# A change to a kernel

A Trainium2 kernel in raw Bass. Each change is traced through the code before it is run; then its result is given, and at the end why.

## The inputs

The reference program's inputs, by name, type and shape:

~~~text
L0_attn_x: float32 [4, 1024, 128]
L0_attn_qkv_w: float32 [128, 384]
L0_attn_qkv_b: float32 [384]
L0_attn_out_w: float32 [128, 128]
L0_attn_out_b: float32 [128]
L0_ffn_router_w: float32 [8, 128]
L0_ffn_rg: float32 [8, 128, 512]
L0_ffn_ru: float32 [8, 128, 512]
L0_ffn_rd: float32 [8, 512, 128]
L0_ffn_sg: float32 [128, 1024]
L0_ffn_su: float32 [128, 1024]
L0_ffn_sd: float32 [1024, 128]
L1_attn_ln_gamma: float32 [128]
L1_attn_ln_beta: float32 [128]
L1_attn_Wq: float32 [128, 128]
L1_attn_bq: float32 [128]
L1_attn_Wk: float32 [128, 128]
L1_attn_bk: float32 [128]
L1_attn_Wv: float32 [128, 128]
L1_attn_bv: float32 [128]
L1_attn_Wo: float32 [128, 128]
L1_attn_bo: float32 [128]
L1_attn_mu: float32 [1, 1, 1, 1]
L1_ffn_wqkv: float32 [2, 128, 1536]
L1_ffn_q_scale: float32 [2, 64]
L1_ffn_k_scale: float32 [2, 64]
L1_ffn_wo: float32 [2, 512, 128]
L1_ffn_ln_g: float32 [2, 128]
L1_ffn_ln_b: float32 [2, 128]
L1_ffn_w1: float32 [2, 128, 682]
L1_ffn_b1: float32 [2, 682]
L1_ffn_w2: float32 [2, 341, 128]
L1_ffn_b2: float32 [2, 128]
L2_attn_g: float32 [1]
L2_attn_uv_w: float32 [640, 128]
L2_attn_gamma: float32 [2, 128]
L2_attn_beta: float32 [2, 128]
L2_attn_w_rel: float32 [255]
L2_attn_o_w: float32 [128, 256]
L2_attn_res_scale: float32 [128]
L2_ffn_router_w: float32 [8, 128]
L2_ffn_wg: float32 [8, 128, 512]
L2_ffn_wu: float32 [8, 128, 512]
L2_ffn_wd: float32 [8, 512, 128]
L3_attn_Wq: float32 [128, 128]
L3_attn_Wk: float32 [128, 128]
L3_attn_Wv: float32 [128, 128]
L3_attn_Wb: float32 [16, 128]
L3_attn_Wo: float32 [128, 128]
L3_attn_conv_q: float32 [128, 4]
L3_attn_conv_k: float32 [128, 4]
L3_attn_conv_v: float32 [128, 4]
L3_attn_o_norm_w: float32 [8]
L3_ffn_W1: float32 [128, 512]
L3_ffn_b1: float32 [512]
L3_ffn_quantum_phases: float32 [512]
L3_ffn_quantum_weights_real: float32 [512]
L3_ffn_quantum_weights_imag: float32 [512]
L3_ffn_W2: float32 [512, 128]
L3_ffn_b2: float32 [128]
~~~

## The kernel

This version passes the check below. Parts that the changes do not touch are left out, as marked.

~~~python
from contextlib import ExitStack
import numpy as np
import concourse.bass as bass
from concourse import mybir
F32 = mybir.dt.float32
BF16 = mybir.dt.bfloat16
I32 = mybir.dt.int32
ALU = mybir.AluOpType
ACT = mybir.ActivationFunctionType
AX = mybir.AxisListType.X
NT = 4096
NC = 32
NB = 4
T = 1024
# ... lines 15 to 21 left out
    def up(self, key=None, by=1):
        self.n += by
        self.at[key] = self.n
        return self.sem, by
class Rehearsal:
    def then_inc(self, sem, by):
        return self
# ... lines 29 to 36 left out
    def wait_ge(self, signal, key=LAST):
        if key is LAST:
            count = signal.n
        else:
            count = signal.at[key] if self.real else signal.at.get(key, 0)
        if self.met.get(signal, 0) < count:
            self.met[signal] = count
            if self.real:
                self.op.wait_ge(signal.sem, count)
class Banks:
    def __init__(self):
        self.of, self.until = {}, {}
    def take(self, e, bank, key, *until):
        for signal, event in self.until.get(bank, ()):
            e.wait_ge(signal, event)
        self.until[bank] = until
        self.of[key] = bank
        return bank
class Ring:
    def __init__(self, *banks):
        self.b, self.i = banks, 0
    def next(self):
        b = self.b[self.i % len(self.b)]
        self.i += 1
        return b
# ... lines 62 to 65 left out
    def sig(self, name):
        if name not in self.signals:
            self.signals[name] = Signal(self.ctx.enter_context(self.nc.semaphore(name)))
        return self.signals[name]
    def sb(self, shape, dt=F32, c=None):
        self.n += 1
        return (c or self.ctx).enter_context(self.nc.sbuf_tensor(f"t{self.n}", shape, dt))
# ... lines 73 to 75 left out
    def stage(self, pe=None, act=None, dve=None, pool=None, sp=None, keep=()):
# ... lines 77 to 108 left out
def program(nc, a, out):
    ctx = ExitStack()
    with ctx:
        core = Core(nc, ctx)
        sb, dram, stage, sig = core.sb, core.dram, core.stage, core.sig
        PS = ctx.enter_context(nc.psum_tensor("PS", [128, 8, 512], F32))
        PM, PV, SC = sig("pe_products"), sig("pe_weighted"), sig("pe_scores")
        AC, PW = sig("act_done"), sig("act_weights")
        DV, DG = sig("dve_done"), sig("dve_gated")
        PO = sig("pool_done")
        LD = sig("loaded")
        X = sb([128, NC, 128])
        ident = sb([128, 128])
        XN = sb([128, NC, 128])
        XT = sb([128, NT])
        stats = sb([128, NC, 6])
# ... lines 125 to 127 left out
        ring_s = sb([128, 128])
        def take(e, bank, key, *until):
            return core.banks.take(e, bank, key, *until)
        def bank(key):
            return core.banks.of[key]
        def bc3(v, n=NC, f=128):
            return v.unsqueeze(1).broadcast_to([128, n, f])
        def rows4(b):
            return PS[:, b, :].rearrange("p (c f) -> p c f", c=4)
        def chunk4(t, j):
            return t[:, 4 * j:4 * j + 4, :]
# ... lines 139 to 163 left out
        def turn_pe(e, src, tag, ring, wait, evac, n=NC):
# ... lines 165 to 180 left out
        def turn_dve_scaled(e, dst, tag, scale, bias, n=NC):
# ... lines 182 to 189 left out
        def norm_stage(src, dst, eps, tag, turned=None, load=None, scale=None, bias=None, counted=False,
                       pool=None, also_sp=None):
            def sp(e):
                load(e)
            def pe(e):
                if load:
                    e.wait_ge(LD, "x")
                def wait(j):
                    e.wait_ge(DV, (tag, 4 * j + 2))
                    e.wait_ge(AC, (tag, 4 * j + 3))
                turn_pe(e, dst, tag, Ring(*range(8)), wait, only_dve if scale is not None else alternate)
            def act(e):
                norm_act(e, src, dst, tag)
                if turned is not None and scale is None:
                    turn_act(e, turned, tag)
            def dve(e):
                if load:
                    e.wait_ge(LD, "x")
                norm_dve(e, src, dst, eps, tag, counted)
                if turned is None:
                    return
                if scale is None:
                    turn_dve(e, turned, tag)
                else:
                    turn_dve_scaled(e, turned, tag, scale, bias)
            stage(pe=pe if turned is not None else None, act=act, dve=dve, sp=sp if load else also_sp,
                  pool=pool)
        def attention(first, wq, wk, wv, bq, bk, bvb, wo, extra, load, row, mix=None, also=None):
            with ExitStack() as c:
# ... lines 219 to 261 left out
                PVB, MISC = 6, 7
# ... lines 263 to 549 left out
                    def then():
                        e.wait_ge(DV)
                        return e.op
# ... lines 553 to 691 left out
                            e.op.tensor_tensor(xo, rows4(bank((what, *i))), xo, ALU.add).then_inc(*DV.up(("proj", b, j)))
# ... lines 693 to 696 left out
                    def then():
                        e.wait_ge(PO)
                        return e.op
# ... lines 700 to 712 left out
                            e.op.tensor_tensor(X[:], X[:], bc3(row[:]), ALU.add).then_inc(*PO.up("bias"))
# ... lines 714 to 800 left out
        RT, GZ, SH = sig("route_in"), sig("zeros_out"), sig("shared_in")
# ... lines 802 to 909 left out
                def then():
                    e.wait_ge(DV)
                    return e.op
# ... lines 913 to 1078 left out
                    def order():
                        for x in range(3):
                            yield "fetch", x
                        yield "flip", 0
                        for x in range(8):
                            if x < 7:
                                yield "flip", x + 1
                            yield "up", x
                            if x:
                                yield "down", x - 1
                            if x + 3 < 8:
                                yield "fetch", x + 3
                        yield "down", 7
# ... lines 1092 to 1182 left out
                def order():
                    yield "route", 0, 0
                    for j in range(8):
                        for f in range(nf):
                            yield "up", j, f
                            i = nf * j + f
                            if i % 2 and i < 24:
                                yield ("sums" if i in (7, 11) else "route"), j, f
                        if j:
                            yield "down", j - 1, 0
                    yield "down", 7, 0
# ... lines 1194 to 1219 left out
                def act(e):
                    mix.route_act(e)
                    for what, j, f in order():
                        if what == "up":
                            i = nf * j + f
                            e.wait_ge(PM, ("g", j, f))
                            if i > 3:
                                e.wait_ge(DV, ((i - 4) // nf, (i - 4) % nf))
                            e.op.activation(SG[i % 4][:], PS[:, bank(("g", j, f)), :], ACT.Silu).then_inc(
                                *AC.up((j, f)))
                def dve(e):
                    steps = mix.route_dve(e)
                    for what, j, f in order():
                        if what == "route":
                            next(steps, None)
                        elif what == "up":
                            e.wait_ge(PM, ("u", j, f))
                            e.wait_ge(AC, (j, f))
                            if j > 1:
                                e.wait_ge(PM, ("d", j - 2))
                            e.op.tensor_tensor(H[j % 2][:, f, :], SG[(nf * j + f) % 4][:],
                                               PS[:, bank(("u", j, f)), :], ALU.mult).then_inc(*DV.up((j, f)))
                        elif what == "down":
                            e.wait_ge(PM, ("d", j))
                            xo = chunk4(X, j)
                            e.op.tensor_tensor(xo, rows4(bank(("d", j))), xo, ALU.add).then_inc(*DV.up(("x", j)))
# ... lines 1246 to 1253 left out
                def pe(e):
                    def wait(j):
                        e.wait_ge(DV, ("xa", 4 * j + 2))
                        e.wait_ge(AC, ("xa", 4 * j + 3))
                    turn_pe(e, XA, "xa", Ring(*range(8)), wait, only_dve)
                def act(e):
                    e.wait_ge(DV, "var")
                    e.op.activation(rs[:], rs[:], ACT.Sqrt).then_inc(*AC.up("root"))
                    e.wait_ge(DV, "var2")
                    e.op.activation(r2[:], r2[:], ACT.Sqrt).then_inc(*AC.up("root2"))
                    e.wait_ge(DV, "nm2")
                    for ch in range(1, NC, 2):
                        e.op.activation(XA[:, ch, :], X[:, ch, :], ACT.Identity, bias=n2[:, ch:ch + 1],
                                        scale=r2[:, ch:ch + 1]).then_inc(*AC.up(("xa", ch)))
                def dve(e):
                    def then():
                        e.wait_ge(DV)
                        return e.op
# ... lines 1272 to 1306 left out
        def local_layers(ahead):
# ... lines 1308 to 1312 left out
            with ExitStack() as c0:
# ... lines 1314 to 1569 left out
                            def then():
                                e.wait_ge(DV)
                                return e.op
# ... lines 1573 to 1682 left out
                def local_ffn(l):
                    with ExitStack() as c:
# ... lines 1685 to 1704 left out
                        def sp(e):
                            e.op.dma_start(wqkv[:], a["L1_ffn_wqkv"][1]).then_inc(*W1.up("w", 16))
                            load_wo(e, 1)
# ... lines 1708 to 1739 left out
                        def act(e):
# ... lines 1741 to 1744 left out
                            for what, j, k in order():
# ... lines 1746 to 1755 left out
                                elif what == "up":
# ... lines 1757 to 1760 left out
                                    e.op.activation(SG[k][0:n, :], PS[0:n, bank(("g", j, k)), :], ACT.Gelu,
                                                    bias=b1[0:n, 3 + k:4 + k]).then_inc(*AC.up((j, k)))
# ... lines 1763 to 1820 left out
                                e.op.tensor_tensor(to, to, bc3(b2[:], 4), ALU.add).then_inc(*PO.up(("rest", j)))
# ... lines 1822 to 1825 left out
        def layer_two():
            sc = 128.0 ** -0.5
            with ExitStack() as c:
# ... lines 1829 to 1840 left out
                with ExitStack() as c1:
                    XS = sb([128, NC, 128], c=c1)
                    sv, cc = sb([128, NC], c=c1), sb([128, NC], c=c1)
                    def sp(e):
                        e.op.dma_start(gg[:], a["L2_attn_g"].unsqueeze(0).broadcast_to([128, 1])).then_inc(
                            *LD.up("g", 16))
                        mix.consts(e)
                        for t, src in ((w, a["L2w"]), (gam, a["L2g"]), (rope, a["rope2"].rearrange("k p t -> p k t")),
                                       (w254, a["L2_attn_w_rel"][254:255].unsqueeze(0).broadcast_to([128, 1])),
                                       (wr, a["L2r2"]), (ow, a["L2o"]),
                                       (res, a["L2_attn_res_scale"].unsqueeze(0).broadcast_to([128, 128]))):
                            e.op.dma_start(t[:], src).then_inc(*GC.up("w", 16))
                    def pe(e):
                        ring = Ring(*range(8))
                        def rows(tag):
                            def wait(j):
                                e.wait_ge(DV, (tag, 4 * j + 2))
                                e.wait_ge(AC, (tag, 4 * j + 3))
                            return wait
                        turn_pe(e, XN, "xn", ring, rows("xn"), alternate)
                        turn_pe(e, XS, "xs", ring, rows("xs"), alternate)
                    def act(e):
                        e.wait_ge(DV, "var")
                        e.op.activation(rs[:], rs[:], ACT.Sqrt).then_inc(*AC.up("root"))
                        e.op.activation(sv[:], mv[:, :, 1], ACT.Sqrt).then_inc(*AC.up("spread"))
                        e.wait_ge(DV, "nm")
                        for ch in range(1, NC, 2):
                            e.op.activation(XN[:, ch, :], X[:, ch, :], ACT.Identity, bias=nm[:, ch:ch + 1],
                                            scale=rs[:, ch:ch + 1]).then_inc(*AC.up(("xn", ch)))
                        turn_act(e, XT, "xn")
                        e.wait_ge(DV, "cc")
                        for ch in range(1, NC, 2):
                            e.wait_ge(AC, ("xn", ch))
                            e.op.activation(XS[:, ch, :], XN[:, ch, :], ACT.Copy, scale=cc[:, ch:ch + 1]).then_inc(
                                *AC.up(("xs", ch)))
                        turn_act(e, XST, "xs")
                    def dve(e):
                        def then():
                            e.wait_ge(DV)
                            return e.op
# ... lines 1881 to 1904 left out
                def unit(bs):
                    route = bs[0] == 0
                    last = bs[-1]
                    with ExitStack() as c1:
# ... lines 1909 to 1920 left out
                        def order():
# ... lines 1922 to 1960 left out
                        def sp(e):
                            if route:
                                mix.zeros(e)
                                for x in range(mix.slots):
                                    mix.weights(e, x)
                        def pool(e):
                            if route:
# ... lines 1968 to 1971 left out
                                for j in range(NC // 4):
                                    e.wait_ge(PO)
                                    e.op.tensor_tensor(XR[:], chunk4(XN, j), bc3(res[:], 4), ALU.mult).then_inc(
                                        *PO.up())
                                    e.wait_ge(PO)
                                    e.op.tensor_tensor(chunk4(X, j), chunk4(X, j), XR[:], ALU.add).then_inc(
# ... lines 1978 to 1986 left out
                        def pe(e):
                            ring = Ring(0, 1, 2) if route else Ring(0, 1, 2, 3)
# ... lines 1989 to 1992 left out
                            for what, b, jb in order():
# ... lines 1994 to 1996 left out
                                elif what in ("base", "u"):
                                    for x, q in enumerate((0, 128) if what == "u" else (512, 640)):
                                        for hf in range(2):
                                            bk = take(e, ring.next(), (what, b, x, hf), (AC, (what, b, x, hf)))
# ... lines 2001 to 2003 left out
                                elif what == "v":
                                    for j in range(8):
                                        bk = take(e, ring.next(), ("v", b, j), (AC, ("v", b, j)))
                                        e.op.matmul(PS[:, bk, 0:256], XST[:, t0 + 128 * j:t0 + 128 * j + 128],
                                                    w[:, 256:512], start=True, stop=True).then_inc(*PM.up(("v", b, j)))
                                elif what == "score":
                                    e.wait_ge(DV, ("turned", b, 1))
                                    for hf in range(2):
                                        edge = jb < 2 and hf
                                        bk = take(e, ring.next(), ("s", b, jb, hf),
# ... lines 2014 to 2028 left out
                                elif what == "out":
                                    for j in range(2):
                                        bk = take(e, ring.next(), ("out", b, j), (DV, ("x", b, j)))
                                        e.wait_ge(DV, ("o", b, 1))
                                        for q in range(4):
                                            cs = slice((4 * j + q) * 128, (4 * j + q + 1) * 128)
# ... lines 2035 to 2038 left out
                        def act(e):
                            for what, b, jb in order():
                                if what in ("base", "u"):
                                    if what == "u" and b > bs[0]:
                                        e.wait_ge(DV, ("o", b - 1, 1))
                                    if what == "base" and b > bs[0]:
                                        e.wait_ge(DV, ("turned", b - 1, 1))
# ... lines 2046 to 2061 left out
                                elif what == "score":
# ... lines 2063 to 2066 left out
                                    for hf in range(2):
# ... lines 2068 to 2071 left out
                                        else:
                                            e.wait_ge(PM, ("s", b, jb, hf))
                                            t = e.op.activation(o, PS[:, bank(("s", b, jb, hf)), :], ACT.Relu,
                                                                scale=sc, bias=w254[:, 0:1])
# ... lines 2076 to 2078 left out
                        def dve(e):
                            def then():
                                e.wait_ge(DV)
                                return e.op
# ... lines 2083 to 2086 left out
                            for what, b, jb in order():
# ... lines 2088 to 2120 left out
                                elif what == "out":
                                    if route:
                                        e.wait_ge(PO, ("res", 2 * b + 1))
                                    for j in range(2):
                                        e.wait_ge(PM, ("out", b, j))
                                        xo = X[:, 8 * b + 4 * j:8 * b + 4 * j + 4, :]
                                        then().tensor_tensor(xo, rows4(bank(("out", b, j))), xo, ALU.add).then_inc(
# ... lines 2128 to 2137 left out
        def delta_net(ffn):
            C = 4
            NG = T // C
            G = 8
            NGR = NG // G
            HALF = NG // 2
            with ExitStack() as c:
                KL = sb([128, 8, C, NG], c=c)
# ... lines 2146 to 2148 left out
                XNf = XN[:].rearrange("p c f -> p (c f)")
# ... lines 2150 to 2156 left out
                with ExitStack() as c1:
                    cv = sb([128, 3, 4], c=c1)
                    wb = sb([128, 32], c=c1)
# ... lines 2160 to 2174 left out
                    GI, BI, KI, QI = sig("gram_in"), sig("beta_in"), sig("k_root_in"), sig("q_square_in")
# ... lines 2176 to 2188 left out
                    def sp(e):
# ... lines 2190 to 2211 left out
                        e.wait_ge(PO, "bias")
# ... lines 2213 to 2216 left out
                    def pe(e):
                        e.wait_ge(DV, "diagonals")
                        e.wait_ge(AC, "diagonals")
# ... lines 2220 to 2239 left out
                        for n, (k, b) in enumerate(work):
                            bk = 2 * (n % 2)
# ... lines 2242 to 2267 left out
                    def act(e):
                        e.wait_ge(CW)
                        for k in range(3):
                            for j in (1, 3):
                                e.op.activation(DG[:, k, j, :], ident[:], ACT.Copy, scale=cv[:, k, j:j + 1]).then_inc(
                                    *AC.up("diagonals"))
                        ffn.theta_act(e)
                        for n, (k, b) in enumerate(work):
# ... lines 2276 to 2287 left out
                            if k == 1:
                                e.wait_ge(AC, ("silu", n))
                                e.op.activation(XNf[:, T * b:T * b + T], SP[:, n % 3, :], ACT.Square).then_inc(
# ... lines 2291 to 2314 left out
                    def dve(e):
                        def then():
                            e.wait_ge(DV)
                            return e.op
# ... lines 2319 to 2324 left out
                        e.op.memset(wb[:], 0.0).then_inc(*DV.up())
                        e.wait_ge(CW)
                        for k in range(3):
                            for j in (0, 2):
                                e.op.tensor_scalar(DG[:, k, j, :], ident[:], cv[:, k, j:j + 1], None, ALU.mult
                                                   ).then_inc(*DV.up("diagonals"))
                        then().tensor_copy(wb[:, 0:16], w[:, 512:528]).then_inc(*DV.up())
# ... lines 2332 to 2391 left out
                    stage(pe=pe, act=act, dve=dve, pool=ffn.bias_pool, sp=sp)
                PP = sb([128, 128], c=c)
                KS = [BL[:, 256 * i:256 * i + 256].rearrange("p (n d c) -> p n d c", n=G, d=8) for i in range(2)]
                NS = [BL[:, 512 + 256 * i:768 + 256 * i].rearrange("p (n c d) -> p n c d", n=G, c=C) for i in range(2)]
                UP = [sb([128, G, 4, C, 9], c=c) for _ in range(2)]
                SO = [sb([128, 4, C, G], c=c) for _ in range(2)]
                ON = sb([128, 4, T // 2], c=c)
                OF = sb([128, NB, T // 2], c=c)
                RS = RK[:].rearrange("p (c n) -> p c n", c=C)
# ... lines 2401 to 2406 stand in the diff
                    return PS[:, x // 2, 160 * (x % 2):160 * (x % 2) + 160].rearrange("p (m d c) -> p m d c", m=4, d=8)
# ... lines 2408 to 2416 stand in the diff
                def brought(e, x, m):
                    for b in range(NB):
# ... lines 2419 to 2434 stand in the diff
                                            stop=m == 3)
                        t.then_inc(*PM.up(("ss", g)))
# ... lines 2437 to 2446 stand in the diff
                            lo = tokens(x).start + 128 * q
# ... lines 2448 to 2459 stand in the diff
                        for b in range(NB):
                            proj(x, b)
                def act(e):
                    def lay(g):
                        i, ns = g % 2, slice(G * g, G * g + G)
                        if g > 1:
                            e.wait_ge(DV, ("stepped", G * (g - 1) - 1))
# ... lines 2467 to 2470 left out
                        e.op.copy(KS[i][:], KL[:, :, :, ns].rearrange("p d c n -> p n d c")).then_inc(
                            *AC.up(("k", g)))
                    def square(g):
                        e.wait_ge(PO if g < NGR - 1 else DV, ("o", g))
                        if g > 1:
                            e.wait_ge(PM, ("ss", g - 2))
                        e.op.activation(SO[g % 2][:], WV[:, 8:12, :, G * g:G * g + G], ACT.Square).then_inc(
                            *AC.up(("square", g)))
                    def root(x):
# ... lines 2480 to 2492 stand in the diff
                            if g > 1:
# ... lines 2494 to 2499 stand in the diff
                    square(NGR - 1)
                    root(2)
                    e.wait_ge(DV, ("out", 2))
                    brought(e, 2, 1)
                def outputs(e, g, then, S):
                    ns = slice(G * g, G * g + G)
                    sh = SHs[g % 2].rearrange("p (n x c) -> p n x c", n=G, c=C + 1)
                    to = TO.rearrange("p (m n c d) -> p m n c d", m=4, n=G, c=C)
# ... lines 2508 to 2520 left out
                def dve(e):
                    def then():
                        e.wait_ge(DV)
                        return e.op
                    for lo in (0, 64):
                        e.op.tensor_tensor(PP[:, lo:lo + 64], ident[:, 0:64], ident[:, 64:128], ALU.add).then_inc(
                            *DV.up("pairs"))
                    e.op.memset(state(0)[:, :, :, C], 0.0).then_inc(*DV.up())
                    def mean(x):
                        lo, hi = PIECES[x]
                        e.wait_ge(QI)
                        e.wait_ge(PM, ("ss", hi // G - 1))
# ... lines 2533 to 2535 left out
                        ).then_inc(*DV.up(("mean", x)))
# ... lines 2537 to 2539 left out
                        then().reciprocal(rs_, rs_).then_inc(*DV.up(("recip", x)))
                    def normed(x):
# ... lines 2542 to 2547 stand in the diff
                            *DV.up(("out", x)))
                    def add(x, b):
# ... lines 2550 to 2557 stand in the diff
                        st = state(n)
                        un = PS[:, n % 8 // 2, 320 + 16 * (n % 2):336 + 16 * (n % 2)]
                        if n == G:
                            e.wait_ge(OW)
                            e.op.tensor_scalar(wo[:], wo[:], nw[:, 0:1], None, ALU.mult).then_inc(*DV.up("wo"))
                        for what, x, b in when.get(g, ()) if s == 0 else ():
                            if what == "mean":
                                mean(x)
                            elif what == "root":
                                root(x)
                            elif what == "out":
# ... lines 2569 to 2574 stand in the diff
                                             NS[i][:, s].unsqueeze(1).broadcast_to([128, 4, C, 8]),
                                             ALU.mult).then_inc(*DV.up())
                        e.wait_ge(AC, ("v", g))
# ... lines 2578 to 2593 left out
                    e.wait_ge(AC, ("kept", 2 * NGR - 1))
                    e.wait_ge(PO, ("o", NGR - 2))
                    outputs(e, NGR - 1, then, DV)
# ... lines 2597 to 2607 stand in the diff
                        return e.op
                    e.wait_ge(QI)
                    for g in range(NGR - 1):
                        e.wait_ge(AC, ("kept", 2 * g + 1))
                        outputs(e, g, then, PO)
                stage(pe=pe, act=act, dve=dve, pool=pool, sp=sp)
        class LastFfn:
            MAGIC = 12582912.0
            PI = 3.1415925
            TURN = 1 / (2 * np.pi)
            def __init__(self, c):
                self.w1 = sb([128, 512], c=c)
                self.w2 = sb([128, 4, 128], c=c)
                self.b2 = None
                (self.b1, self.th, self.wr, self.wi, self.z, self.n0, self.s_, self.co, self.A, self.wb) = [
                    sb([128, 4], c=c) for _ in range(10)]
                self.FW = sig("sine_in")
            def load(self, e):
                e.op.dma_start(self.b2, a["L3_ffn_b2"].unsqueeze(0).broadcast_to([128, 128])).then_inc(
                    *self.FW.up("w", 16))
                for t, name in ((self.b1, "b1"), (self.th, "quantum_phases"), (self.wr, "quantum_weights_real"),
                                (self.wi, "quantum_weights_imag")):
                    e.op.dma_start(t[:], a["L3_ffn_" + name].rearrange("(k p) -> p k", k=4),
                                   allow_slow_non_contiguous=True).then_inc(*self.FW.up("w", 16))
                e.op.dma_start(self.w1[:], a["L3_ffn_W1"]).then_inc(*self.FW.up("w", 16))
                e.op.dma_start(self.w2[:], a["L3_ffn_W2"].rearrange("(k p) f -> p k f", p=128)).then_inc(
                    *self.FW.up("w", 16))
            def bias_pool(self, e):
                e.wait_ge(self.FW)
                for j in range(NB):
                    xo = X[:, 8 * j:8 * j + 8, :]
                    e.wait_ge(DV, ("products", j))
                    e.op.tensor_tensor(xo, xo, bc3(self.b2, 8), ALU.add).then_inc(*PO.up("bias"))
            def theta_act(self, e):
                s_, co, z = self.s_, self.co, self.z
                e.wait_ge(DV, "z")
                e.op.activation(s_[:], z[:], ACT.Sin).then_inc(*AC.up())
                e.op.activation(co[:], z[:], ACT.Abs).then_inc(*AC.up("abs"))
                e.wait_ge(DV, "quarter")
                e.op.activation(co[:], co[:], ACT.Sin).then_inc(*AC.up("cos"))
            def theta_dve(self, e):
                MAGIC, PI, TURN = self.MAGIC, self.PI, self.TURN
                b1, th, wr, wi, z, n0, s_, co, A, wb = (self.b1, self.th, self.wr, self.wi, self.z, self.n0, self.s_,
                                                        self.co, self.A, self.wb)
                C1 = 6.28125
                C2 = float(np.float32(np.round((2 * np.pi - C1) * 2 ** 20) / 2 ** 20))
                C3 = float(np.float32(2 * np.pi - C1 - C2))
                def then():
                    e.wait_ge(DV)
                    return e.op
                e.wait_ge(self.FW)
                e.op.tensor_copy(z[:], th[:]).then_inc(*DV.up())
                then().tensor_scalar(n0[:], z[:], TURN, MAGIC, ALU.mult, ALU.add).then_inc(*DV.up())
                then().tensor_scalar(n0[:], n0[:], MAGIC, None, ALU.subtract).then_inc(*DV.up())
# ... lines 2662 to 2665 left out
                then().scalar_tensor_tensor(out=wb[:], in0=b1[:], scalar=0.1, in1=z[:], op0=ALU.mult,
                                            op1=ALU.add).then_inc(*DV.up())
                then().tensor_scalar(wb[:], wb[:], TURN, None, ALU.mult).then_inc(*DV.up("turn"))
                e.wait_ge(AC, "abs")
                e.op.tensor_scalar(co[:], co[:], -1.0, float(np.pi / 2), ALU.mult, ALU.add).then_inc(
                    *DV.up("quarter"))
                e.wait_ge(AC, "cos")
                e.op.tensor_tensor(co[:], co[:], wr[:], ALU.mult).then_inc(*DV.up())
                then().tensor_tensor(s_[:], s_[:], wi[:], ALU.mult).then_inc(*DV.up())
# ... lines 2675 to 2772 stand in the diff
            cs_ = sb([128, 2, T], c=c)
            bv = sb([128, 128], c=c)
            wo = sb([128, 128], c=c)
            row = sb([128, 128], c=c)
            with ExitStack() as c1:
                mix = Mixture(c, c1, "L0_ffn_", ("rg", "ru", "rd"), "L0r", False, 8)
                sg, su, sd = sb([128, 1024], c=c1), sb([128, 1024], c=c1), sb([128, 8, 128], c=c1)
                def load_x(e):
                    e.op.dma_start(X[:], a["L0_attn_x"].rearrange("b (c p) f -> p (b c) f", p=128)).then_inc(
                        *LD.up("x", 16))
                    e.op.dma_start(ident[:], a["ident"]).then_inc(*LD.up("x", 16))
# ... lines 2784 to 2788 left out
                norm_stage(X, XN, 1e-5, "n0", XT, load_x, pool=mix.zero_pool)
# ... lines 2790 to 2798 left out
                def add_row(e):
                    e.wait_ge(LD)
                    e.op.tensor_tensor(X[:], X[:], bc3(row[:]), ALU.add).then_inc(*PO.up())
# ... lines 2802 to 2805 left out
        with ExitStack() as c0:
            ahead = LocalLoads(c0)
            with ExitStack() as c:
# ... lines 2809 to 2821 left out
                def first_norm(e):
                    for ch in range(NC):
                        e.op.tensor_scalar(XN[:, ch, :], X[:, ch, :], rs[:, ch:ch + 1], nm[:, ch:ch + 1], ALU.mult,
# ... lines 2825 to 2827 left out
                          (nmu[:, 0:1], gb[:, 4:5], mup), None, row, also=first_norm)
            local_layers(ahead)
        layer_two()
# ... lines 2831 to 2837 stand in the diff
    c = {}
    c["ident"] = _np.eye(128, dtype=f)
    c["ones"] = _np.ones((128, 128), f)
# ... lines 2841 to 2845 left out
    co, si = _np.cos(ang).astype(f).T, _np.sin(ang).astype(f).T
# ... lines 2847 to 2857 left out
    co, si = _np.cos(ang), _np.sin(ang)
# ... lines 2859 to 2873 left out
def _layouts(a):
# ... lines 2875 to 2880 left out
    bq, bk = b[0:128], b[128:256]
# ... lines 2882 to 2918 left out
~~~

## The check

Each version is built for the chip and then run in the instruction-level simulator with its race detector on. The run must end, and the outputs must be finite and agree with the reference within bounds. A version can fail by a data race, a semaphore race, a deadlock, NaN or inf, wrong values, a read of memory that it has not written, or a refusal by the build. The simulator fills memory that was never written with NaN and refuses most reads of bytes that still belong to an earlier tile.

## Change 1, to the kernel above

~~~diff
--- before.py
+++ after.py
@@ -2401,6 +2401,21 @@
                 SHs = [XNf[:, i * G * 160:(i + 1) * G * 160] for i in range(2)]
                 TO = XNf[:, 2 * G * 160:2 * G * 160 + G * 128]
                 OIN = [sig(f"delta_in{i}") for i in range(3)]
+                STORE = sig("stored")
+                MAGIC, TURN, FW = ffn.MAGIC, ffn.TURN, ffn.FW
+                w1, w2, b1, A, wb = ffn.w1, ffn.w2, ffn.b1, ffn.A, ffn.wb
+                RT, ST = sb([128, 512], c=c), XNf[:, 2 * G * 160 + G * 128:NT]
+                DC, DA = ring_s, stats[:].rearrange("p c s -> p (c s)")[:, 0:128]
+                wbs, MG = sb([128, 4], c=c), sb([128, 2], c=c)
+                HID, REST = 6, 7
+                NEAR = 1 - 2e-6
+                def hidden_rows(j, k):
+                    if j < 5:
+                        t = (ON[:].rearrange("p m n -> p (m n)"), OF[:].rearrange("p m n -> p (m n)"))[j % 2]
+                        return t[:, 512 * k:512 * k + 512].rearrange("p (q n) -> p q n", q=4)
+                    return KL[:, 4 * (j % 2) + k, :, 0:128]
+                def down_bank(j):
+                    return 5 if j < 4 else 4 if j < 7 else 0
                 ss = [PS[:, 4 + h, :].rearrange("p (c n) -> p c n", c=C) for h in range(2)]
                 def state(n):
                     x = n % 8
@@ -2408,9 +2423,12 @@
                 PIECES = ((0, HALF), (HALF, HALF + 96), (HALF + 96, NG))
                 when = {19: [("mean", 0, 0)], 20: [("root", 0, 0)], 21: [("out", 0, 0)], 30: [("mean", 1, 0)],
                         31: [("root", 1, 0), ("out", 1, 0)]}
-                for b in range(NB):
-                    when.setdefault(23 + b, []).append(("proj", 0, b))
-                    when.setdefault(24 + b, []).append(("add", 0, b))
+                for b, g in enumerate((22, 23, 25, 26)):
+                    when.setdefault(g, []).append(("proj", 0, b))
+                    when.setdefault(g + 1, []).append(("add", 0, b))
+                for j in range(7):
+                    when.setdefault(4 * j + 4, []).append(("down", 0, j))
+                    when.setdefault(4 * j + 5, []).append(("whole", 0, j))
                 def tokens(x):
                     lo, hi = PIECES[x]
                     return slice(lo % HALF * C, lo % HALF * C + (hi - lo) * C)
@@ -2419,16 +2437,61 @@
                         e.op.dma_start(OF[64 * m:64 * m + 64, b, tokens(x)], ON[halves(b, m), :, tokens(x)]).then_inc(
                             *OIN[x].up("in", 16))
                 def sp(e):
+                    xo = out.rearrange("b (c p) f -> p (b c) f", p=128)
                     for x in range(3):
                         e.wait_ge(DV, ("out", x))
                         if x == 1:
                             e.wait_ge(PM, ("proj", 0, NB - 1))
                         for m in range(1 if x == 2 else 2):
                             brought(e, x, m)
+                        if x == 0:
+                            for b in range(NB):
+                                e.wait_ge(DV, ("x", 0, b))
+                                e.wait_ge(DV, ("whole", 2 * b))
+                                e.op.dma_start(chunk4(xo, 2 * b), chunk4(X, 2 * b)).then_inc(*STORE.up("out", 16))
+                    for b in range(NB):
+                        e.wait_ge(DV, ("x", 1, b))
+                        cs = slice(8 * b + 4, 8 * b + 7)
+                        e.op.dma_start(xo[:, cs, :], X[:, cs, :]).then_inc(*STORE.up("out", 16))
+                    e.wait_ge(DV, "x")
+                    for b in range(NB):
+                        cs = slice(8 * b + 7, 8 * b + 8)
+                        e.op.dma_start(xo[:, cs, :], X[:, cs, :]).then_inc(*STORE.up("out", 16))
+                    e.wait_ge(STORE, "out")
                 def pe(e):
                     e.wait_ge(DV, "pairs")
+                    e.wait_ge(FW)
+                    def product(i, b, stop):
+                        j, k = i // 4, i % 4
+                        return e.op.matmul(PS[:, b, :], w1[:, 128 * k:128 * k + 128], XT[:, 512 * j:512 * j + 512],
+                                           start=True, stop=stop)
+                    def hidden(i):
+                        take(e, REST, ("h", i), (AC, ("turned", i)))
+                        product(i, REST, True).then_inc(*PM.up(("h", i)))
+                    def rest(i):
+                        take(e, REST, ("r", i), (AC, ("sin", i)))
+                        product(i, REST, False)
+                        e.wait_ge(AC, ("turns", i))
+                        e.op.matmul(PS[:, REST, :], DC[:], RT[:], start=False, stop=True).then_inc(*PM.up(("r", i)))
+                    def full(i):
+                        take(e, HID, ("full", i), (AC, ("relu", i)))
+                        product(i, HID, False)
+                        e.wait_ge(AC, ("sin", i))
+                        e.op.matmul(PS[:, HID, :], DA, ST, start=False, stop=True).then_inc(*PM.up(("full", i)))
+                    def down(j):
+                        b = take(e, down_bank(j), ("d", j), (DV, ("whole", j)))
+                        if j == 4:
+                            e.wait_ge(DV, ("mean", 0))
+                        e.wait_ge(AC, ("relu", 4 * j + 3))
+                        for q in range(4):
+                            for k in range(4):
+                                t = e.op.matmul(PS[:, b, q * 128:(q + 1) * 128], hidden_rows(j, k)[:, q, :],
+                                                w2[:, k, :], start=k == 0, stop=k == 3)
+                        t.then_inc(*PM.up(("d", j)))
                     def sums(g):
                         e.wait_ge(AC, ("square", g))
+                        if g == NGR // 2:
+                            e.wait_ge(DV, ("whole", 3))
                         x = G * g % HALF
                         for m in range(4):
                             t = e.op.matmul(ss[g // (NGR // 2)][:, :, x:x + G], PP[:], SO[g % 2][:, m], start=m == 0,
@@ -2437,10 +2500,12 @@
                     def proj(x, b):
                         n = (PIECES[x][1] - PIECES[x][0]) * C // 128
                         if x < 2:
-                            bk = take(e, 6 + b % 2, ("proj", x, b), (DV, ("x", x, b)))
+                            bk = take(e, 6 + b % 2 if x else 4, ("proj", x, b), (DV, ("x", x, b)))
                             at_ = 0
                         else:
                             bk, at_ = 4, 128 * b
+                            e.wait_ge(DV, ("x", 0, NB - 1))
+                            e.wait_ge(DV, ("whole", 6))
                         e.wait_ge(OIN[x], "in")
                         e.wait_ge(DV, "wo")
                         for q in range(n):
@@ -2448,12 +2513,19 @@
                             t = e.op.matmul(PS[:, bk, at_ + q * 128:at_ + (q + 1) * 128], OF[:, b, lo:lo + 128], wo[:],
                                             start=True, stop=True)
                         t.then_inc(*PM.up(("proj", x, b)))
+                    e.wait_ge(AC, "diagonals")
                     for g in range(NGR):
+                        hidden(g)
                         for what, x, b in when.get(g, ()):
                             if what == "proj":
                                 proj(x, b)
+                            elif what == "down":
+                                down(b)
+                        rest(g)
+                        full(g)
                         if g > 1:
                             sums(g - 2)
+                    down(7)
                     sums(NGR - 2)
                     sums(NGR - 1)
                     for x in (1, 2):
@@ -2480,13 +2552,38 @@
                         e.wait_ge(DV, ("mean", x))
                         rs_ = RS[:, :, PIECES[x][0]:PIECES[x][1]]
                         e.op.activation(rs_, rs_, ACT.Sqrt).then_inc(*AC.up(("root", x)))
+                    def turns(i):
+                        e.wait_ge(PM, ("h", i))
+                        e.op.activation(RT[:], PS[:, REST, :], ACT.Identity, bias=wb[:, i % 4:i % 4 + 1],
+                                        scale=0.1 * TURN).then_inc(*AC.up(("turned", i)))
+                        e.op.activation(DA, ident[:], ACT.Copy, scale=A[:, i % 4:i % 4 + 1]).then_inc(*AC.up())
+                        for x in range(2):
+                            e.wait_ge(AC)
+                            e.op.activation(RT[:], RT[:], ACT.Identity, bias=MG[:, x:x + 1]).then_inc(
+                                *AC.up(("turns", i)))
+                    def sine(i):
+                        e.wait_ge(PM, ("r", i))
+                        e.op.activation(ST, PS[:, REST, :], ACT.Sin, bias=wbs[:, i % 4:i % 4 + 1],
+                                        scale=0.1 * NEAR).then_inc(*AC.up(("sin", i)))
+                    def relu(i):
+                        j, k = i // 4, i % 4
+                        e.wait_ge(PM, ("full", i))
+                        if j > 1:
+                            e.wait_ge(PM, ("d", j - 2))
+                        e.op.activation(hidden_rows(j, k), PS[:, HID, :].rearrange("p (q n) -> p q n", q=4), ACT.Relu,
+                                        bias=b1[:, k:k + 1]).then_inc(*AC.up(("relu", i)))
                     lay(0)
+                    e.wait_ge(FW)
+                    e.wait_ge(QI)
+                    e.wait_ge(DV, "near")
+                    e.op.activation(DC[:], ident[:], ACT.Copy, scale=-1 / (0.1 * TURN)).then_inc(*AC.up("diagonals"))
                     for g in range(NGR):
                         if g + 1 < NGR:
                             lay(g + 1)
                         for what, x, b in when.get(g, ()):
                             if what == "mean":
                                 root(x)
+                        turns(g)
                         for x in range(2):
                             u = 2 * g + x
                             e.wait_ge(DV, ("stepped", 4 * u + 3))
@@ -2494,6 +2591,10 @@
                                 e.wait_ge(PO, ("outs", g - 2))
                             e.op.copy(SHs[g % 2][:, 640 * x:640 * x + 640].rearrange("p (a n) -> p a n", a=2),
                                       PS[:, 2 * (u % 2):2 * (u % 2) + 2, 0:320]).then_inc(*AC.up(("kept", u)))
+                            if x:
+                                relu(g)
+                            else:
+                                sine(g)
                         if g > 1:
                             square(g - 2)
                     square(NGR - 2)
@@ -2542,6 +2643,8 @@
                         lo, hi = PIECES[x]
                         if x:
                             e.wait_ge(OIN[0], "in")
+                        else:
+                            e.wait_ge(PM, ("d", 4))
                         then().tensor_tensor(
                             ON[:, :, tokens(x)].rearrange("p m (n c) -> p m c n", c=C), WV[:, 8:12, :, lo:hi],
                             RS[:, :, lo:hi].unsqueeze(1).broadcast_to([128, 4, C, hi - lo]), ALU.mult).then_inc(
@@ -2550,8 +2653,16 @@
                         n = (PIECES[x][1] - PIECES[x][0]) * C // 128
                         c0 = 8 * b + PIECES[x][0] * C // 128
                         e.wait_ge(PM, ("proj", x, b))
-                        e.op.tensor_tensor(X[:, c0:c0 + n, :], rows4(6 + b % 2)[:, 0:n], X[:, c0:c0 + n, :], ALU.add
-                                           ).then_inc(*DV.up(("x", x, b)))
+                        then().tensor_tensor(X[:, c0:c0 + n, :], rows4(bank(("proj", x, b)))[:, 0:n],
+                                             X[:, c0:c0 + n, :], ALU.add).then_inc(*DV.up(("x", x, b)))
+                    def whole(j):
+                        e.wait_ge(PM, ("d", j))
+                        then().tensor_tensor(chunk4(X, j), rows4(down_bank(j)), chunk4(X, j), ALU.add).then_inc(
+                            *DV.up(("whole", j)))
+                    e.wait_ge(FW)
+                    e.op.tensor_scalar(wbs[:], wb[:], 2 * np.pi * NEAR, None, ALU.mult).then_inc(*DV.up())
+                    e.op.memset(MG[:, 0:1], MAGIC).then_inc(*DV.up())
+                    e.op.memset(MG[:, 1:2], -MAGIC).then_inc(*DV.up("near"))
                     for n in range(NG):
                         g, s, u = n // G, n % G, n // 4
                         i = g % 2
@@ -2569,6 +2680,8 @@
                                 normed(x)
                             elif what == "add":
                                 add(x, b)
+                            elif what == "whole":
+                                whole(b)
                         e.wait_ge(AC, ("nw", g))
                         then().tensor_tensor(UP[i][:, s, :, :, 0:8],
                                              st[:, :, :, C].unsqueeze(2).broadcast_to([128, 4, C, 8]),
@@ -2597,11 +2710,12 @@
                     mean(2)
                     root(2)
                     normed(2)
+                    whole(7)
                     for b in range(NB):
                         add(1, b)
                     e.wait_ge(PM, ("proj", 2, NB - 1))
                     xo = X[:].rearrange("p (b c) f -> p b c f", b=NB)[:, :, 7, :]
-                    e.op.tensor_tensor(xo, rows4(4), xo, ALU.add).then_inc(*DV.up("x"))
+                    then().tensor_tensor(xo, rows4(4), xo, ALU.add).then_inc(*DV.up("x"))
                 def pool(e):
                     def then():
                         e.wait_ge(PO)
@@ -2675,98 +2789,6 @@
                 then().tensor_tensor(A[:], co[:], s_[:], ALU.add).then_inc(*DV.up())
                 then().scalar_tensor_tensor(out=A[:], in0=A[:], scalar=0.1, in1=wi[:], op0=ALU.mult,
                                             op1=ALU.mult).then_inc(*DV.up())
-        def phase_ffn(ffn):
-            STORE = sig("stored")
-            MAGIC, TURN, FW = ffn.MAGIC, ffn.TURN, ffn.FW
-            w1, w2, b1, A, wb = ffn.w1, ffn.w2, ffn.b1, ffn.A, ffn.wb
-            with ExitStack() as c:
-                H = [sb([128, 4, 512], c=c) for _ in range(2)]
-                Wt = [sb([128, 2, 512], c=c) for _ in range(3)]
-                Yt = [sb([128, 2, 512], c=c) for _ in range(2)]
-                def order():
-                    for n in range(19):
-                        if n < 16:
-                            yield "up", n
-                        if 0 < n < 17:
-                            yield "tail", n - 1
-                        if 1 < n < 18:
-                            yield "relu", n - 2
-                        if n > 3 and n % 2 == 0:
-                            yield "down", (n - 4) // 2
-                def sp(e):
-                    xo = out.rearrange("b (c p) f -> p (b c) f", p=128)
-                    for j in range(8):
-                        e.wait_ge(DV, ("x", j))
-                        e.op.dma_start(chunk4(xo, j), chunk4(X, j)).then_inc(*STORE.up("out", 16))
-                    e.wait_ge(STORE, "out")
-                def pe(e):
-                    ring, ring2 = Ring(0, 2, 4), Ring(6, 7)
-                    e.wait_ge(FW)
-                    for what, n in order():
-                        if what == "up":
-                            b = take(e, ring.next(), ("h", n), (DV, ("tail", n)), (AC, ("turns", n)))
-                            for x in range(2):
-                                k = 2 * (n % 2) + x
-                                t = e.op.matmul(PS[:, b + x, :], w1[:, 128 * k:128 * k + 128],
-                                                XT[:, 512 * (n // 2):512 * (n // 2) + 512], start=True, stop=True)
-                            t.then_inc(*PM.up(("h", n)))
-                        elif what == "down":
-                            j = n
-                            b = take(e, ring2.next(), ("d", j), (DV, ("x", j)))
-                            e.wait_ge(AC, ("relu", 2 * j + 1))
-                            for q in range(4):
-                                for k in range(4):
-                                    t = e.op.matmul(PS[:, b, q * 128:(q + 1) * 128],
-                                                    H[j % 2][:, k, q * 128:(q + 1) * 128], w2[:, k, :], start=k == 0,
-                                                    stop=k == 3)
-                            t.then_inc(*PM.up(("d", j)))
-                def act(e):
-                    for what, n in order():
-                        if what == "up":
-                            b = bank(("h", n))
-                            e.wait_ge(PM, ("h", n))
-                            if n > 2:
-                                e.wait_ge(DV, ("tail", n - 3))
-                            for x in range(2):
-                                k = 2 * (n % 2) + x
-                                e.op.activation(Wt[n % 3][:, x, :], PS[:, b + x, :], ACT.Identity,
-                                                bias=wb[:, k:k + 1], scale=0.1 * TURN).then_inc(*AC.up(("turns", n)))
-                        elif what == "tail":
-                            e.wait_ge(DV, ("part", n))
-                            e.op.activation(Wt[n % 3][:], Wt[n % 3][:], ACT.Sin, scale=-2 * np.pi * (1 - 1.2e-7)
-                                            ).then_inc(*AC.up(("sin", n)))
-                        elif what == "relu":
-                            e.wait_ge(DV, ("tail", n))
-                            for x in range(2):
-                                k = 2 * (n % 2) + x
-                                h = H[n // 2 % 2][:, k, :]
-                                e.op.activation(h, h, ACT.Relu, bias=b1[:, k:k + 1]).then_inc(*AC.up(("relu", n)))
-                def dve(e):
-                    def then():
-                        e.wait_ge(DV)
-                        return e.op
-                    for what, n in order():
-                        if what == "up":
-                            w, y = Wt[n % 3], Yt[n % 2]
-                            e.wait_ge(AC, ("turns", n))
-                            e.op.tensor_scalar(y[:], w[:], MAGIC, MAGIC, ALU.add, ALU.subtract).then_inc(*DV.up())
-                            then().tensor_tensor(w[:], y[:], w[:], ALU.subtract).then_inc(*DV.up(("part", n)))
-                        elif what == "tail":
-                            b = bank(("h", n))
-                            j = n // 2
-                            e.wait_ge(AC, ("sin", n))
-                            if j > 1:
-                                e.wait_ge(PM, ("d", j - 2))
-                            for x in range(2):
-                                k = 2 * (n % 2) + x
-                                e.op.scalar_tensor_tensor(out=H[j % 2][:, k, :], in0=Wt[n % 3][:, x, :],
-                                                          scalar=A[:, k:k + 1], in1=PS[:, b + x, :], op0=ALU.mult,
-                                                          op1=ALU.add).then_inc(*DV.up(("tail", n)))
-                        elif what == "down":
-                            xo = chunk4(X, n)
-                            e.wait_ge(PM, ("d", n))
-                            e.op.tensor_tensor(xo, rows4(bank(("d", n))), xo, ALU.add).then_inc(*DV.up(("x", n)))
-                stage(pe=pe, act=act, dve=dve, sp=sp)
         with ExitStack() as c:
             w = sb([128, 640], c=c)
             bqk = sb([128, 4], c=c)
@@ -2831,7 +2853,6 @@
         with ExitStack() as c:
             ffn = LastFfn(c)
             delta_net(ffn)
-            phase_ffn(ffn)
 def _constants():
     import numpy as _np
     f = _np.float32
~~~

### Trace

1. Hunks, in order.
- Setup: `STORE`, aliases of the `ffn` tiles, `RT` (2 KiB per partition), `ST` = XNf[3584:4096], `DC` = ring_s, `DA` = stats[0:128], `wbs`, `MG`, banks `HID` 6 and `REST` 7, `hidden_rows` over ON/OF/KL, `down_bank` 5/4/0.
- `when`: proj(0,b) at g = 22, 23, 25, 26, each add one group later; down(j) at 4j+4, whole(j) at 4j+5.
- `sp`: output stores move here.
- `pe`: hidden, rest, full, down; bank 4 for proj(0).
- `act`: turns, sine, relu. `dve`: whole, wbs, MG, an added wait on d 4 in normed(0).
- `phase_ffn` and its call go.

2. New names. `wb` was the [128,32] tile of the first stage and is rebound only after that stage's `stage(...)` call, so the second stage sees `ffn.wb`. `RT` shadows the semaphore of that name; the printed part of delta_net shows no earlier use of it. XT was read by the removed stage after delta_net, so it still holds FFN input here. `A` and `wb` come from the theta work: `ffn.theta_act(e)` is printed in stage one; its DVE call falls in an omitted part.

3. ST. SHs covers 0:2560, TO covers 2560:3584, so ST is the free 512 columns. Could the earlier q-square traffic still use XNf? ACT runs `e.wait_ge(QI)` before the loop, ahead of the first sine. The omitted lines hide what else reads XNf.

4. Bank 7, i=0. hidden(0) writes it with start and stop. ACT turned(0) reads it. `take(e, REST, ("r", i), ...)` waits for turned(0), then the product writes with start=True, stop=False. PE waits turns(0) and adds DC·RT with start=False. No other matmul enters bank 7 between the two, so the has_written bits stay set. sine(0) reads, and hidden(1) waits for sin(0). Middle trip i=20 and last i=31 have the same chain.

5. Bank 6. full(i) waits relu(i-1), writes product, waits sin(i), adds DA·ST, and relu(i) reads after PM ("full", i). DA is rewritten in turns(i+1) after PM h(i+1). That matmul is issued after full(i); the Trainium skill's TensorE page states matmuls complete in program order, so the old DA and ST have been consumed. RT likewise: h(i+1) follows rest(i).

6. RT chain on ACT. turned, then DA, then for x=0 and x=1 `e.wait_ge(AC)` before each in-place add. The key ("turns", i) ends at the second add, so PE sees the rounded value. DA's increment precedes it.

7. Bank 5: down(0..3) at g = 4, 8, 12, 16 alternate with whole(0..3), each take waiting for the previous whole. sums(16) is run in PE trip 18 and waits `("whole", 3)`, done at DVE g=17. sums(0..15) use bank 4. No overlap.

8. Bank 4: sums(15) runs in PE trip 17; mean(0) at DVE g=19 reads it; down(4) at trip 20 waits ("mean", 0). Then proj 0 (22), proj 1 (23), down 5 (24), proj 2 (25), proj 3 (26), down 6 (28), every take waiting for the previous reader: whole 4 (21), add 0 (23), add 1 (24), whole 5 (25), add 2 (26), add 3 (27). proj(2,b) bypasses take but waits ("x",0,3) and ("whole",6).

9. Could those same-group waits deadlock? At trip 23 PE does hidden(23), then waits for add 0 at n=184. DVE reaches n=184 with copies from ACT trip 22, which needs rest(22) and full(22), already issued in PE trip 22. ACT trip 23 blocks only in sine(23). Trip 25 is alike: DVE whole 5 needs d 5 from trip 24. At 20, down(4) needs relu(19) and mean(0), neither needing rest(20). No cycle.

10. mean(1) at g=30 reads bank 5 while sums go on. sums(28) waits square(28), placed in ACT trip 30 after kept(61), which waits stepped 247. mean(1) is issued at n=240 on DVE. Ordered.

11. Bank 0, down(7): does the last recurrence still use it? It waits relu(31), issued on ACT after kept(62) and kept(63); kept(63) waits stepped 255. ScalarE is strict FIFO per the Trainium skill's PSUM page, and AC counts include the copies. The step body is partly left out, so what follows the "stepped" increment is unseen; the last `outputs` works on SBUF copies.

12. Hidden buffers. ON serves j=0,2,4, OF j=1,3; 4·512 floats fit each. relu(8) waits d 0, relu(12) d 1, relu(16) d 2. normed(0) at DVE g=21 overwrites ON after `e.wait_ge(PM, ("d", 4))`; the ON→OF DMAs follow out 0, hence also d 3. KL takes j=5,6,7: relu(20) writes lanes 4-7, n 0:128, when lay is at g=21, reading n≥168. j=7 reuses lanes 4-7 after d 5. Shapes [128,4,128] agree with the rearranged bank. An omitted line near `lay` could read KL elsewhere; nothing printed does.

13. Removed waits: the H, Wt and Yt waits leave with their buffers. The old X stores waited ("x", j). New: rows 8b..8b+3 wait add 0 and whole(2b); rows 8b+4..8b+6 wait add(1,b), which DVE issues after whole(7); row 8b+7 waits "x". All 32 rows are stored, and sp waits STORE. sp blocks on whole 6 (g=29) before the x=1 DMAs, which need out 1 (g=31); nothing before g=31 needs those.

14. Tail. down(7) → sums(30), sums(31) → proj(1,b) in banks 6/7 behind relu(31) and sin(31). DVE: outputs, mean(2) on ss 31, root, normed(2), whole(7) on d 7, adds. proj(2) waits OIN[2], sent by sp and ACT after out 2. Closed.

15. Values. RT = 0.1·TURN·h + wb turns, rounded by ±MAGIC in fp32. rest gives h − N/(0.1·TURN); scaled by 0.1·NEAR with bias 2π·NEAR·wb this is NEAR·2π(t − N). Errors near 1e-6 lie inside the π·2e-6 ≈ 6e-6 margin for small N. full adds A·sin to h, and relu adds b1, equal to the old formula.

16. Operands: ACT reads PSUM and writes SBUF, PE writes only PSUM, all fp32, with N=512 per bank. Space grows by RT plus 24 bytes; the total cannot be formed from printed lines.

17. No printed fault remains. The riskiest access is down(4) writing bank 4 over ss, closed by `e.wait_ge(DV, ("mean", 0))`, followed by KL reuse. Residual risk is SBUF space and omitted uses of ring_s, stats or KL. The forecast is a pass.

Verdict before the run: it passes the check (chance of passing: 79 in 100).

### Result

The version passed the check. It also gave the right result on a Trainium2 chip.

## Why change 1 passed

A near version failed with a data race:

~~~text
RaceCondition: Single-core race (core 0)
WRITE(t3) without proper synchronization with prior op READ(t3) that updates q_square_in to 80, but this WRITE only waited on q_square_in >= 0. The prior op is SDMA packets on HWDGE queue of SP (qSPDynamicHW) engines 0,1,2,3,4,5,6,7,8,9,10,11,12,13,14,15 (#1166 on engine 0).
Prior Instruction I-34315 :  SP DMACopy out=[dt.float32@t352_set+65536:[[1024, 16], [1, 1024]]] in=[dt.float32@t3_set+3072:[[4096, 16], [1, 1024]]] queue=qSPDynamicHW mode=Copy oob_is_err=True cce_op=AluOpType.bypass single_packet=False ant_dge_precooked=False  update:S[q_square_in]+=16
[cut]
~~~

From that version to this one (the hunks that bear on the fault; 2 others are left out):

~~~diff
--- before.py
+++ after.py
@@ -2574,4 +2575,5 @@
                     lay(0)
                     e.wait_ge(FW)
+                    e.wait_ge(QI)
                     e.wait_ge(DV, "near")
                     e.op.activation(DC[:], ident[:], ACT.Copy, scale=-1 / (0.1 * TURN)).then_inc(*AC.up("diagonals"))
~~~

The place most likely to break is ACT's write of `ST`, which is `XNf[:, 2 * G * 160 + G * 128:NT]`, columns 3584 to 4095 of XN. XN is the third tile allocated in the printed setup, so it matches t3 in the message.

The near version's named read is an SP DMA from t3, offset 3072, 1024 elements per row, row step 4096. It covers columns 3072 to 4095, including all of `ST`. It raises q_square_in to 80, while the racing write waited only for 0.

The near version lacked ACT's `e.wait_ge(QI)`. The passing version has it ahead of the `DC` write and the loop, so the first `sine(0)` follows the full count of those DMAs.

The writer is cut from the message; likely it is `sine`. `SHs` ends at column 2560. `TO` (2560 to 3583) overlaps the read too, but Pool, which runs all but the last `outputs`, waits for `QI` first, and DVE runs the last one after `mean`, which also waits for `QI`.

The rule comes from the Trainium skill's DMA page: only the full semaphore count shows that a DMA is finished, so here ACT's write over the source of these DMAs needs that wait. The message applies it. In the passing kernel before the change, nothing printed wrote those last 512 columns at this stage; `ST` is new.

The trace in hindsight. The forecast was right. Step 3 decided it: it asked whether q-square traffic still used XNf and closed the doubt with ACT's `e.wait_ge(QI)`.

Step 9 says "ACT trip 23 blocks only in sine(23)". False: before it, `lay(24)` waits for stepped 183 and the copy for u = 46 waits for stepped 187.

Step 12 says "relu(20) writes lanes 4-7". False: it writes lane 4; relu 20 to 23 together fill lanes 4 to 7.

Steps 2, 3, 11, 12, 16 and 17 left omitted code or the space total open. The pass settles those doubts for the check, and the chip result was also right.

To carry over. When a change gives a free-looking slice of a tile to a new writer, find the DMAs from an earlier stage that still read that slice, and check that the writing engine's first write is ordered after a wait for their full count.
